# Router softmax exponentials moved to the Scalar engine, expert ranking taken from logits, and the route and experts stages joined in one block

A Trainium2 kernel in raw Bass, reviewed for correctness before it was run.

## The reference

~~~python
import numpy as np
import jax
import jax.numpy as jnp
def _softmax(x, axis=-1):
    return jax.nn.softmax(x, axis=axis)
def _gelu(x):
    return jax.nn.gelu(x, approximate=True)
def _silu(x):
    return jax.nn.silu(x)
def _sigmoid(x):
    return jax.nn.sigmoid(x)
def _layernorm(x, axis=-1, eps=1e-05):
    m = jnp.mean(x, axis=axis, keepdims=True)
    v = jnp.var(x, axis=axis, keepdims=True)
    return (x - m) / jnp.sqrt(v + eps)
def _scatter_add(tgt, idx, src, axis=0):
    return tgt.at[idx].add(src)
def _segment_sum(src, seg, n):
    return jax.ops.segment_sum(src, seg, n)
kernel_name = 'mk_seq_preln_d1_jaxref_r4_e9fa6a'
def setup_inputs(seed: int=0):
    np.random.seed(seed)
    _w = jnp.asarray
    def _L0_attn_setup():
        import jax, jax.numpy as jnp
        import numpy as np
        DIM = 256
        NUM_HEADS = 16
        HEAD_DIM = DIM // NUM_HEADS
        TAU = 1.0
        LAMBDA_JUMP = 0.6
        LAMBDA_LOCAL = 0.4
        MIN_ENTROPY = 0.5
        WINDOW = 3
        EPS = 1e-10
        def local_diffusion_kernel(seq_len, strength, window=WINDOW):
            i = jnp.arange(seq_len)
            d = i[:, None] - i[None, :]
            k = jnp.where(jnp.abs(d) <= window, jnp.exp(-d.astype(jnp.float32) ** 2 / (2.0 * strength ** 2)), 0.0)
            return k / (k.sum(axis=-1, keepdims=True) + EPS)
        key = jax.random.key(seed)
        ks = jax.random.split(key, 9)
        scale = 0.02
        x = jax.random.normal(ks[0], (2, 512, DIM), dtype=jnp.float32)
        Wq = jax.random.normal(ks[1], (DIM, DIM), dtype=jnp.float32) * scale
        bq = jax.random.normal(ks[2], (DIM,), dtype=jnp.float32) * scale
        Wk = jax.random.normal(ks[3], (DIM, DIM), dtype=jnp.float32) * scale
        bk = jax.random.normal(ks[4], (DIM,), dtype=jnp.float32) * scale
        Wv = jax.random.normal(ks[5], (DIM, DIM), dtype=jnp.float32) * scale
        bv = jax.random.normal(ks[6], (DIM,), dtype=jnp.float32) * scale
        Wo = jax.random.normal(ks[7], (DIM, DIM), dtype=jnp.float32) * scale
        bo = jax.random.normal(ks[8], (DIM,), dtype=jnp.float32) * scale
        return {'x': x, 'Wq': Wq, 'bq': bq, 'Wk': Wk, 'bk': bk, 'Wv': Wv, 'bv': bv, 'Wo': Wo, 'bo': bo}
    _L0_attn_in = _L0_attn_setup()
    def _L0_ffn_setup():
        import jax, jax.numpy as jnp
        import numpy as np
        key = jax.random.key(seed)
        ks = jax.random.split(key, 6)
        B, L, D, E = (4, 512, 256, 4)
        H = 4 * D
        x = jax.random.normal(ks[0], (B, L, D), dtype=jnp.float32)
        rW1 = jax.random.normal(ks[1], (D, 2 * D), dtype=jnp.float32) * (2.0 / D) ** 0.5
        rb1 = jnp.zeros((2 * D,), dtype=jnp.float32)
        rW2 = jax.random.normal(ks[2], (2 * D, E), dtype=jnp.float32) * (2.0 / (2 * D)) ** 0.5
        rb2 = jnp.zeros((E,), dtype=jnp.float32)
        We1 = jax.random.normal(ks[3], (E, D, H), dtype=jnp.float32) * (2.0 / D) ** 0.5
        be1 = jnp.zeros((E, H), dtype=jnp.float32)
        We2 = jax.random.normal(ks[4], (E, H, D), dtype=jnp.float32) * (2.0 / H) ** 0.5
        be2 = jnp.zeros((E, D), dtype=jnp.float32)
        return {'x': x, 'rW1': rW1, 'rb1': rb1, 'rW2': rW2, 'rb2': rb2, 'We1': We1, 'be1': be1, 'We2': We2, 'be2': be2}
    _L0_ffn_in = _L0_ffn_setup()
    _d = {'L0_attn_x': _L0_attn_in['x'], 'L0_attn_Wq': _L0_attn_in['Wq'], 'L0_attn_bq': _L0_attn_in['bq'], 'L0_attn_Wk': _L0_attn_in['Wk'], 'L0_attn_bk': _L0_attn_in['bk'], 'L0_attn_Wv': _L0_attn_in['Wv'], 'L0_attn_bv': _L0_attn_in['bv'], 'L0_attn_Wo': _L0_attn_in['Wo'], 'L0_attn_bo': _L0_attn_in['bo'], 'L0_ffn_rW1': _L0_ffn_in['rW1'], 'L0_ffn_rb1': _L0_ffn_in['rb1'], 'L0_ffn_rW2': _L0_ffn_in['rW2'], 'L0_ffn_rb2': _L0_ffn_in['rb2'], 'L0_ffn_We1': _L0_ffn_in['We1'], 'L0_ffn_be1': _L0_ffn_in['be1'], 'L0_ffn_We2': _L0_ffn_in['We2'], 'L0_ffn_be2': _L0_ffn_in['be2']}
    _x0 = _d['L0_attn_x']
    _d['L0_attn_x'] = jax.random.normal(jax.random.fold_in(jax.random.key(seed), 1), (2, 2048, 256), dtype=_x0.dtype)
    del _x0
    return _d
def reference(L0_attn_x, L0_attn_Wq, L0_attn_bq, L0_attn_Wk, L0_attn_bk, L0_attn_Wv, L0_attn_bv, L0_attn_Wo, L0_attn_bo, L0_ffn_rW1, L0_ffn_rb1, L0_ffn_rW2, L0_ffn_rb2, L0_ffn_We1, L0_ffn_be1, L0_ffn_We2, L0_ffn_be2):
    def _L0_attn_ref(x, Wq, bq, Wk, bk, Wv, bv, Wo, bo):
        import jax, jax.numpy as jnp
        import numpy as np
        DIM = 256
        NUM_HEADS = 16
        HEAD_DIM = DIM // NUM_HEADS
        TAU = 1.0
        LAMBDA_JUMP = 0.6
        LAMBDA_LOCAL = 0.4
        MIN_ENTROPY = 0.5
        WINDOW = 3
        EPS = 1e-10
        def local_diffusion_kernel(seq_len, strength, window=WINDOW):
            i = jnp.arange(seq_len)
            d = i[:, None] - i[None, :]
            k = jnp.where(jnp.abs(d) <= window, jnp.exp(-d.astype(jnp.float32) ** 2 / (2.0 * strength ** 2)), 0.0)
            return k / (k.sum(axis=-1, keepdims=True) + EPS)
        B, S, D = x.shape
        H, hd = (NUM_HEADS, HEAD_DIM)
        Q = (x @ Wq.T + bq).reshape(B, S, H, hd).transpose(0, 2, 1, 3)
        K = (x @ Wk.T + bk).reshape(B, S, H, hd).transpose(0, 2, 1, 3)
        V = (x @ Wv.T + bv).reshape(B, S, H, hd).transpose(0, 2, 1, 3)
        scores = jnp.einsum('bhqd,bhkd->bhqk', Q, K) / (TAU * np.sqrt(hd).astype(np.float32))
        A = jax.nn.softmax(scores, axis=-1)
        entropy = -jnp.sum(A * jnp.log(A + EPS), axis=-1, keepdims=True)
        stable = jax.lax.stop_gradient((entropy >= MIN_ENTROPY).astype(A.dtype))
        A = stable * A + (1.0 - stable) * jax.lax.stop_gradient(A)
        L = local_diffusion_kernel(S, LAMBDA_LOCAL)
        A_stable = LAMBDA_JUMP * A + (1.0 - LAMBDA_JUMP) * L[None, None, :, :]
        out = jnp.einsum('bhqk,bhkd->bhqd', A_stable, V)
        out = out.transpose(0, 2, 1, 3).reshape(B, S, D)
        return out @ Wo.T + bo
    def _L0_ffn_ref(x, rW1, rb1, rW2, rb2, We1, be1, We2, be2):
        import jax, jax.numpy as jnp
        import numpy as np
        E = We1.shape[0]
        top_k = min(2, E)
        rh = jax.nn.gelu(x @ rW1 + rb1, approximate=False)
        router_logits = rh @ rW2 + rb2
        router_probs = jax.nn.softmax(router_logits, axis=-1)
        expert_weights, expert_indices = jax.lax.top_k(router_probs, top_k)
        one_hot = jax.nn.one_hot(expert_indices, E, dtype=x.dtype)
        token_mask = one_hot.sum(axis=2)
        combine_w = (one_hot * expert_weights[..., None]).sum(axis=2)
        out = jnp.zeros_like(x)
        for e in range(E):
            xi = x * token_mask[..., e:e + 1]
            h = jax.nn.gelu(xi @ We1[e] + be1[e], approximate=False)
            yo = h @ We2[e] + be2[e]
            out = out + yo * combine_w[..., e:e + 1]
        return out
    x = L0_attn_x
    x = x + _L0_attn_ref(_layernorm(x, axis=-1), L0_attn_Wq, L0_attn_bq, L0_attn_Wk, L0_attn_bk, L0_attn_Wv, L0_attn_bv, L0_attn_Wo, L0_attn_bo)
    x = x + _L0_ffn_ref(_layernorm(x, axis=-1), L0_ffn_rW1, L0_ffn_rb1, L0_ffn_rW2, L0_ffn_rb2, L0_ffn_We1, L0_ffn_be1, L0_ffn_We2, L0_ffn_be2)
    return x
_drawn_inputs = setup_inputs
def setup_inputs(seed=0):
    import zlib
    import numpy as np
    out = dict(_drawn_inputs(seed))
    spreads = {'L0_ffn_rb1': (0.0, 0.1),
     'L0_ffn_rb2': (0.0, 0.1),
     'L0_ffn_be1': (0.0, 0.1),
     'L0_ffn_be2': (0.0, 0.1)}
    factors = {'L0_attn_Wq': 8.0,
     'L0_attn_bq': 22.08,
     'L0_attn_Wk': 8.0,
     'L0_attn_bk': 64.0,
     'L0_attn_bv': 2.794}
    for name, (base, spread) in spreads.items():
        noise = np.random.default_rng([zlib.crc32(name.encode()), seed]).standard_normal(out[name].shape)
        drawn = base * np.exp(spread * noise) if base else spread * noise
        out[name] = jnp.asarray(drawn.astype(out[name].dtype))
    for name, factor in factors.items():
        out[name] = (out[name] * factor).astype(out[name].dtype)
    return out
~~~

## The kernel before

This version passed the check below.

Parts that the change does not touch are left out, as marked.

~~~python
import math
from contextlib import ExitStack
import numpy as np
import concourse.bass as bass
from concourse import mybir
F32 = mybir.dt.float32
F32R = mybir.dt.float32r
BF16 = mybir.dt.bfloat16
ALU = mybir.AluOpType
ACT = mybir.ActivationFunctionType
AXIS = mybir.AxisListType
I32 = mybir.dt.int32
U32 = mybir.dt.uint32
P = 128
BATCH, SEQ, DIM = 2, 2048, 256
HEADS = 16
HD = DIM // HEADS
TOKENS = BATCH * SEQ
TILES = TOKENS // P
BT = 4
BLOCK = BT * P
BLOCKS = TOKENS // BLOCK
BPS = SEQ // BLOCK
ST = SEQ // P
KD = DIM // P
NHEADS = BATCH * HEADS
EXPERTS, HIDDEN, RHID = 4, 1024, 512
MH = HIDDEN // P
MR = RHID // P
JUMP, LOCAL_STRENGTH, WINDOW, EPS = 0.6, 0.4, 3, 1e-10
LN_EPS = 1e-5
PIECES = 2
Q_ROWS, K_ROWS = (0, 1, 0), (0, 0, 1)
STACK = HD * len(Q_ROWS)
SROWS = STACK + PIECES
ROW_TILES = 2
ROW_TILE = P // ROW_TILES
SPLIT = SEQ // ROW_TILES
STACK_ROWS = ROW_TILE + SROWS
STACK_DMAS = 2 * ROW_TILES * len(Q_ROWS)
WIN = P + 2 * WINDOW
BAND = BT * WIN + 2 * WINDOW
LOOK = 20
SHIFT_AT = 13
QUAD = 32
PER_TOKEN = 2
SLOTS = 512
ST_TILES = SLOTS // P
MOE_TILES = PER_TOKEN * TOKENS // SLOTS + EXPERTS - 1
REGION = TOKENS
XS_ROWS = EXPERTS * REGION + SLOTS
GATE_AT, ID_AT, ROW = DIM, DIM + EXPERTS, DIM + 8
CHUNK = 512
W_CHUNKS = 2 * DIM * HIDDEN // (P * CHUNK)
STEPS = TOKENS // SLOTS - 1
# ... lines 56 to 81 left out
def project(nc, ctx, dram, keep):
    def sb(name, shape, dt=F32):
        return ctx.enter_context(nc.sbuf_tensor(name, shape, dt))
    def sem(name):
        return ctx.enter_context(nc.semaphore(name))
# ... lines 87 to 97 left out
    psum = ctx.enter_context(nc.psum_tensor("psum_project", [P, 8, BLOCK], F32))
    ps_t = psum[:, 0:2, :]
    ps_qk = [psum[:, 4 + j, :] for j in range(2 * KD)]
    QK = 2 * KD
# ... lines 102 to 153 left out
    def _(pool):
        nc.gpsimd.memset(half[:], -0.5).then_inc(pool_set, 1)
        nc.gpsimd.memset(v_sb[:, :, 0, :], 0.0).then_inc(pool_set, 1)
        nc.gpsimd.memset(v_sb[:, :, ST + 1, :], 0.0).then_inc(pool_set, 1)
        pool.wait_ge(pool_set, 3)
        with pool.Fori(0, pairs) as i:
            for u in range(2):
                pool.wait_ge(var_ready, 2 * i + u + 1)
                nc.gpsimd.tensor_tensor(rstd[u][:], var[u][:], half[:], ALU.pow).then_inc(rstd_ready, 1)
    @block.vector
    def _(dve):
# ... lines 165 to 258 left out
def attend(nc, ctx, dram, keep):
    def sb(name, shape, dt=F32):
        return ctx.enter_context(nc.sbuf_tensor(name, shape, dt))
    def sem(name):
        return ctx.enter_context(nc.semaphore(name))
# ... lines 264 to 283 left out
    psum = ctx.enter_context(nc.psum_tensor("psum_attend", [P, 8, BLOCK], F32))
# ... lines 285 to 289 left out
    CH = BPS
    CHUNKS = (0, 2, 1, 3)
    SHIFT_DMAS = PIECES * ROW_TILES
# ... lines 293 to 311 left out
    PV_OPEN = 2
    SCORE_ONES = 2 * ROW_TILES
    POOL_SET = SCORE_ONES + 2
    VB = 2
    BANKS = VB * BLOCKS
    SHIFT_HALF = 2 * (ST + 1) + 1
    def v_tiles_before(half):
        return half * TILES // (2 * LOOK)
    BANKS_BEFORE_SHIFT = v_tiles_before(SHIFT_HALF) // 2
# ... lines 321 to 370 left out
    def _(pool):
        for u in range(2):
            for h in range(ROW_TILES):
                row = h * ROW_TILE
                nc.gpsimd.memset(score_k[u][row + QUAD:row + SROWS, :].bitcast(F32), 1.0).then_inc(ones_set, 1)
                pool.wait_ge(ones_set, ROW_TILES * u + h + 1)
        for u in range(2):
            nc.gpsimd.memset(v_ones[u][:], 1.0).then_inc(ones_set, 1)
            pool.wait_ge(ones_set, SCORE_ONES + u + 1)
        nc.gpsimd.memset(heads_sb[:], 1.0).then_inc(o_copied, 1)
        pool.wait_ge(o_copied, 1)
        def stage(n, u):
            nc.gpsimd.tensor_copy(v_ones[u][:, :, 0:HD], v_sb[:, ds(n, 1), 1:ST + 1, :].squeeze(1)
                                  ).then_inc(v_in, 1)
        def add_bias(b):
            for vb in range(VB):
                pool.wait_ge(v_copied, VB * b + vb + 1)
                nc.gpsimd.tensor_tensor(v_tiles(b, vb), v_tiles(b, vb),
                                        bias_v[:].rearrange("p (o h d) -> p o h d", o=1, d=HD)
                                        .broadcast_to([P, 2, HEADS, HD]), ALU.add).then_inc(v_biased, 1)
        with pool.Fori(0, BPS) as b:
            add_bias(b)
# ... lines 393 to 399 left out
        pool.wait_ge(route_in, 16 * 5)
        nc.gpsimd.tensor_copy(w_r1_hi[:], w_r1[:]).then_inc(route_split, 1)
        pool.wait_ge(route_split, 1)
        nc.gpsimd.tensor_tensor(w_r1_lo[:], w_r1[:], w_r1_hi[:].bitcast(F32), ALU.subtract).then_inc(route_split, 1)
        pool.wait_ge(route_split, 2)
        nc.gpsimd.tensor_tensor(x_sb[:], x_sb[:], bias_o[:].unsqueeze(1).broadcast_to([P, TILES, DIM]),
                                ALU.add).then_inc(route_split, 1)
        pool.wait_ge(route_split, 3)
        def split_chunk(n):
            pool.wait_ge(w_in, 16 * (n + 1))
            pool.wait_ge(w_stored, 16 * (n + 1))
            nc.gpsimd.tensor_copy(w_pair[:, 0, :], w_raw[:]).then_inc(w_hi, 1)
            pool.wait_ge(w_hi, n + 1)
            nc.gpsimd.tensor_tensor(w_pair[:, 1, :], w_raw[:], w_pair[:, 0, :].bitcast(F32), ALU.subtract
# ... lines 414 to 422 left out
    def _(dve):
        def maxima(g, t):
            for p in range(2):
                dve.wait_ge(m_ready, 2 * g + p + 1)
                nc.vector.tensor_reduce(part_max[:, t, p:p + 1], ps_m[p].rearrange("q b f -> q (b f)"),
                                        axis=AXIS.X, op=ALU.max).then_inc(m_read, 1)
        def split_shift(m):
            dve.wait_ge(m_read, 2 * ST * (m + 1))
# ... lines 431 to 439 left out
        def normalise(n):
# ... lines 441 to 446 left out
            nc.vector.tensor_tensor(out, tok[:, :, :, 0:HD], inv.unsqueeze(3).broadcast_to([P, BT, BPS, HD]),
                                    ALU.mult).then_inc(tok_used, 1)
        for t in range(ST):
            maxima(t, t)
# ... lines 451 to 615 left out
                    if more_maxima:
                        if kb == 0:
                            pe.wait_ge(tok_copied, n + 1)
                        if kb == SHIFT_AT:
                            pe.wait_ge(shift_copied, n + 2)
                        maxima(g, ahead % ST, mu, 1)
        twice(pe, pairs, body)
        pe.wait_ge(tok_copied, NHEADS)
        transpose_heads(NHEADS)
def route(nc, ctx, dram, keep):
    def sb(name, shape, dt=F32):
        return ctx.enter_context(nc.sbuf_tensor(name, shape, dt))
    def sem(name):
        return ctx.enter_context(nc.semaphore(name))
    x_sb, v_sb, o_sb, ident, jump = (keep[n] for n in ("x", "v", "o", "ident", "jump"))
    w_o, w_r1_hi, w_r1_lo, w_r2, b_r1 = (keep[n] for n in ("w_o", "w_r1_hi", "w_r1_lo", "w_r2", "b_r1"))
    chosen, table = keep["chosen"], keep["table"]
    XROWS = 4
    band = sb("band", [P, BAND])
    half = sb("half_route", [P, BT])
    euler = sb("euler", [P, BT, EXPERTS])
    o_st = sb("o_st", [P, BT, DIM])
    v_st = sb("v_st", [P, BT, DIM])
    v_halo = sb("v_halo", [P, DIM])
    attnT = sb("attnT", [P, KD, BLOCK])
    stats = sb("stats_route", [P, BT, 6])
    mv = sb("mv_route", [P, BT, 2])
    var = sb("var_route", [P, BT])
    rstd = sb("rstd_route", [P, BT])
    xrow = [sb(f"xrow{u}", [P, BT, ROW]) for u in range(XROWS)]
    xT_hi, xT_lo = (sb(n, [P, KD, BLOCK], F32R) for n in ("route_xT_hi", "route_xT_lo"))
    rh = sb("rh", [P, MR, BLOCK])
    logitsT = sb("logitsT", [P, BLOCK])
    b_r2 = sb("b_r2", [P, EXPERTS])
    before = sb("before", [P, 2, EXPERTS, EXPERTS])
    numbers = sb("numbers", [P, 2 * EXPERTS + STEPS + 2 * MOE_TILES])
    ids = sb("ids", [P, TILES])
    counting = sb("counting", [P, 2, P])
    cuts = np.cumsum([0, EXPERTS, STEPS, MOE_TILES, EXPERTS, MOE_TILES])
    regions, full_tiles, tile_at, expert_at, tile_slots = (numbers[:, int(a):int(b)] for a, b in zip(cuts, cuts[1:]))
    logits = sb("logits", [P, BT, EXPERTS])
    top = sb("top", [P, BT])
    prob = sb("prob", [P, BT, EXPERTS])
    beaten = sb("beaten", [P, BT, EXPERTS, EXPERTS])
    level = sb("level", [P, BT, EXPERTS, EXPERTS])
    rank = sb("rank", [P, BT, EXPERTS])
    mask = sb("mask", [P, BT, EXPERTS])
    pick = sb("pick", [P, PER_TOKEN, BT, EXPERTS])
    place = sb("place", [P, BT, EXPERTS])
    free_slot = sb("free_slot", [P, EXPERTS])
    picked = sb("picked", [P, PER_TOKEN, BT, EXPERTS])
    slot = sb("slot", [P, PER_TOKEN, BT])
# ... lines 668 to 678 left out
    psum = ctx.enter_context(nc.psum_tensor("psum_route", [P, 8, BLOCK], F32))
# ... lines 680 to 683 left out
    CELLS = BT * EXPERTS
    ps_place, ps_total = ps_a[0][:, 0:CELLS], ps_a[0][:, CELLS:CELLS + EXPERTS]
    half_set, consts_in = sem("half_set"), sem("route_consts_in")
    band_in, staged = sem("band_in"), sem("staged")
    a_ready = [sem(f"a_ready{m}") for m in range(KD)]
    a_copied = [sem(f"a_copied{m}") for m in range(KD)]
    o_ready, residual = sem("o_ready"), sem("residual")
    stat_step, var_ready, rstd_ready = sem("stat_step"), sem("route_var"), sem("route_rstd")
    xn_ready, t_ready, hi_ready, lo_ready = (sem(n) for n in ("route_xn", "route_t", "hi_ready", "lo_ready"))
    r_ready = [sem(f"r_ready{m}") for m in range(MR)]
    rh_ready = [sem(f"rh_ready{m}") for m in range(MR)]
    lg_ready, lg_copied, lg_tr, lg_read = (sem(n) for n in ("lg_ready", "lg_copied", "lg_tr", "lg_read"))
    gate_step, shifted, exp_ready, mask_ready = (sem(n) for n in ("gate_step", "shifted", "exp_ready", "mask_ready"))
    place_ready, place_read, slot_ready = sem("place_ready"), sem("place_read"), sem("slot_ready")
    scattered, residual_out, first_weights, table_ready = (
        keep[n] for n in ("scattered", "residual_out", "first_weights", "table_ready"))
    CONSTS, SETS = 5, 2 + XROWS
    SCATTERS = PER_TOKEN * BT
    block = ctx.enter_context(nc.Block())
    @block.sync
    def _(sp):
        def all_partitions(name, pattern):
            return dram[name].rearrange(pattern, o=1).partition_broadcast(P)
        def load_band(i):
            if i > 0:
                sp.wait_ge(a_ready[KD - 1], i)
            sp.dma_start(band[:], dram["band"][i % BPS]).then_inc(band_in, 16)
        def store_residual(i):
# ... lines 712 to 715 left out
        for dst, src in ((b_r2[:], all_partitions("rb2", "(o e) -> o e")),
                         (before[:], all_partitions("before", "(o c) e j -> o c e j")),
                         (numbers[:], all_partitions("numbers", "(o n) -> o n")),
                         (ids[:], dram["ids"]), (counting[:], dram["counting"])):
            sp.dma_start(dst, src).then_inc(consts_in, 16)
        for i in range(1, BLOCKS):
            load_band(i)
            store_residual(i - 1)
        sp.wait_ge(staged, BLOCKS)
        sp.dma_start(keep["w"][0][:].bitcast(F32), dram["w_split"][0:W_CHUNKS].rearrange("c p s f -> p c s f")
                     ).then_inc(first_weights, 16)
        store_residual(BLOCKS - 1)
    @block.gpsimd
    def _(pool):
        nc.gpsimd.memset(half[:], -0.5).then_inc(half_set, 1)
        nc.gpsimd.memset(euler[:], math.e).then_inc(half_set, 1)
        for u in range(XROWS):
            nc.gpsimd.memset(xrow[u][:, :, ID_AT:ROW], 0.0).then_inc(half_set, 1)
        pool.wait_ge(half_set, SETS)
        def invert(i):
            pool.wait_ge(var_ready, i + 1)
            nc.gpsimd.tensor_tensor(rstd[:], var[:], half[:], ALU.pow).then_inc(rstd_ready, 1)
        def exponentials(i):
            pool.wait_ge(shifted, i + 1)
            nc.gpsimd.tensor_tensor(prob[:], euler[:], prob[:], ALU.pow).then_inc(exp_ready, 1)
        def scatter(i):
            if i == 0:
                pool.wait_ge(keep["pads_in"], 16 * (NHEADS + 1))
            pool.wait_ge(slot_ready, i + 1)
            for c in range(PER_TOKEN):
                for t in range(BT):
                    at = slot_at[i % 2][:, c * BT + t:c * BT + t + 1]
                    nc.gpsimd.indirect_dma_start(dram["xs"], bass.IndirectOffsetOnAxis(ap=at, axis=0),
                                                 xrow[i % XROWS][:, t, :], None).then_inc(scattered[i % 2], 16)
        invert(0)
        for i in range(BLOCKS):
            if i + 1 < BLOCKS:
                invert(i + 1)
            if i >= 1:
                exponentials(i - 1)
            if i >= 2:
                scatter(i - 2)
        scatter(BLOCKS - 2)
        exponentials(BLOCKS - 1)
        scatter(BLOCKS - 1)
    @block.scalar
    def _(act):
        def stage(i):
            heads, kt = (i // BPS) * HEADS, (i % BPS) * BT
            if i > 0:
                act.wait_ge(a_ready[KD - 1], i)
            def tiles(src, at, n):
                return src[:, heads:heads + HEADS, at:at + n, :].rearrange("p h t d -> p t h d")
            def to(dst):
# ... lines 770 to 776 left out
        def copy_heads(i):
            for m in range(KD):
                act.wait_ge(a_ready[m], i + 1)
                if m == 0 and i > 0:
                    act.wait_ge(o_ready, i)
                nc.scalar.activation(attnT[:, m, :], ps_a[m], ACT.Copy).then_inc(a_copied[m], 1)
        def copy_hi(i):
            act.wait_ge(t_ready, i + 1)
            nc.scalar.activation(xT_hi[:], ps_t, ACT.Copy).then_inc(hi_ready, 1)
        for i in range(3):
            stage(i)
            copy_heads(i)
            if i == 1:
                copy_hi(0)
        for i in range(BLOCKS):
            for m in range(MR):
                act.wait_ge(r_ready[m], i + 1)
                nc.scalar.activation(rh[:, m, :], ps_r[m % 2], ACT.Gelu, bias=b_r1[:, m:m + 1]
                                     ).then_inc(rh_ready[m], 1)
            if i + 1 < BLOCKS:
                copy_hi(i + 1)
            act.wait_ge(lg_ready, i + 1)
            nc.scalar.activation(logitsT[:], ps_r[0], ACT.Copy).then_inc(lg_copied, 1)
            if i + 3 < BLOCKS:
                stage(i + 3)
                copy_heads(i + 3)
    @block.vector
    def _(dve):
        done = [0]
        per_token = [P, BT, EXPERTS]
        versus = [P, BT, EXPERTS, EXPERTS]
        per_pick = [P, PER_TOKEN, BT, EXPERTS]
        per_tile = [P, MOE_TILES, EXPERTS]
        pairwise = [P, EXPERTS, EXPERTS]
        dve.wait_ge(half_set, SETS)
        dve.wait_ge(consts_in, 16 * CONSTS)
        def small(instruction):
            instruction.then_inc(gate_step, 1)
            done[0] += 1
            dve.wait_ge(gate_step, done[0])
        def read_logits(i):
            dve.wait_ge(lg_tr, i + 1)
            nc.vector.tensor_reduce(logits[:], ps_r[1].rearrange("p (c j e) -> p c e j", c=BT, j=MR)[:, :, 0:EXPERTS, :],
                                    axis=AXIS.X, op=ALU.add).then_inc(lg_read, 1)
        def gate(i):
            dve.wait_ge(lg_read, i + 1)
            small(nc.vector.tensor_tensor(logits[:], logits[:], b_r2[:].unsqueeze(1).broadcast_to(per_token), ALU.add))
            small(nc.vector.tensor_reduce(top[:], logits[:], axis=AXIS.X, op=ALU.max))
            nc.vector.tensor_tensor(prob[:], logits[:], top[:].unsqueeze(2).broadcast_to(per_token), ALU.subtract
                                    ).then_inc(shifted, 1)
            dve.wait_ge(exp_ready, i + 1)
            small(nc.vector.tensor_reduce(top[:], prob[:], axis=AXIS.X, op=ALU.add))
            small(nc.vector.reciprocal(top[:], top[:]))
            small(nc.vector.tensor_tensor(prob[:], prob[:], top[:].unsqueeze(2).broadcast_to(per_token), ALU.mult))
            p_j, p_e = prob[:].unsqueeze(2).broadcast_to(versus), prob[:].unsqueeze(3).broadcast_to(versus)
            for c, (scratch, op) in enumerate(((beaten[:], ALU.is_gt), (level[:], ALU.is_ge))):
                small(nc.vector.tensor_tensor(scratch, p_j, p_e, op))
                small(nc.vector.tensor_tensor(scratch, scratch, before[:, c].unsqueeze(1).broadcast_to(versus),
                                              ALU.mult))
            small(nc.vector.tensor_tensor(beaten[:], beaten[:], level[:], ALU.add))
            small(nc.vector.tensor_reduce(rank[:], beaten[:], axis=AXIS.X, op=ALU.add))
            small(nc.vector.tensor_scalar(mask[:], rank[:], 1.5, None, ALU.is_lt))
            nc.vector.tensor_scalar(pick[:, 0], rank[:], 0.5, None, ALU.is_lt).then_inc(mask_ready, 1)
            dve.wait_ge(mask_ready, i + 1)
            small(nc.vector.tensor_tensor(pick[:, 1], mask[:], pick[:, 0], ALU.subtract))
            small(nc.vector.tensor_tensor(xrow[i % XROWS][:, :, GATE_AT:GATE_AT + EXPERTS], prob[:], mask[:],
                                          ALU.mult))
        def give_slots(i):
            dve.wait_ge(place_ready, i + 1)
            before_block = (regions if i == 0 else free_slot[:])
            small(nc.vector.tensor_tensor(place[:], ps_place.rearrange("p (t e) -> p t e", t=BT),
                                          before_block.unsqueeze(1).broadcast_to(per_token), ALU.add))
            nc.vector.tensor_tensor(free_slot[:], ps_total, before_block, ALU.add).then_inc(place_read, 1)
            dve.wait_ge(place_read, i + 1)
            small(nc.vector.tensor_tensor(picked[:], pick[:], place[:].unsqueeze(1).broadcast_to(per_pick), ALU.mult))
            small(nc.vector.tensor_reduce(slot[:], picked[:], axis=AXIS.X, op=ALU.add))
            if i >= 2:
                dve.wait_ge(scattered[i % 2], 16 * SCATTERS * (i // 2))
            nc.vector.tensor_copy(slot_at[i % 2][:], slot[:].rearrange("p c t -> p (c t)")).then_inc(slot_ready, 1)
        def tabulate():
            small(nc.vector.tensor_tensor(count[:], free_slot[:], regions, ALU.subtract))
            small(nc.vector.tensor_tensor(over[:], count[:].unsqueeze(2).broadcast_to([P, EXPERTS, STEPS]),
                                          full_tiles.unsqueeze(1).broadcast_to([P, EXPERTS, STEPS]), ALU.is_gt))
            small(nc.vector.tensor_reduce(tiles_of[:], over[:], axis=AXIS.X, op=ALU.add))
            small(nc.vector.tensor_scalar_add(tiles_of[:], tiles_of[:], 1.0))
            small(nc.vector.tensor_tensor(earlier[:], before[:, 1], tiles_of[:].unsqueeze(1).broadcast_to(pairwise),
                                          ALU.mult))
            small(nc.vector.tensor_reduce(first_tile[:], earlier[:], axis=AXIS.X, op=ALU.add))
            small(nc.vector.memset(reached[:], 0.0))
            small(nc.vector.tensor_tensor(reached[:, :, 0:EXPERTS], tile_at.unsqueeze(2).broadcast_to(per_tile),
                                          first_tile[:].unsqueeze(1).broadcast_to(per_tile), ALU.is_ge))
            small(nc.vector.tensor_tensor(chosen[:], reached[:, :, 0:EXPERTS], reached[:, :, 1:EXPERTS + 1],
                                          ALU.subtract))
            small(nc.vector.scalar_tensor_tensor(shift_of[:], first_tile[:], -float(SLOTS), regions, ALU.mult, ALU.add))
            small(nc.vector.tensor_tensor(by_expert[:], chosen[:], shift_of[:].unsqueeze(1).broadcast_to(per_tile),
                                          ALU.mult))
            small(nc.vector.tensor_reduce(start_of[:], by_expert[:], axis=AXIS.X, op=ALU.add))
            small(nc.vector.tensor_tensor(start_of[:], start_of[:], tile_slots, ALU.add))
            small(nc.vector.tensor_scalar_min(start_of[:], start_of[:], float(EXPERTS * REGION)))
            small(nc.vector.tensor_copy(table[:, 0, :], start_of[:]))
            small(nc.vector.tensor_tensor(by_expert[:], chosen[:], expert_at.unsqueeze(1).broadcast_to(per_tile),
                                          ALU.mult))
            small(nc.vector.tensor_reduce(expert_of[:], by_expert[:], axis=AXIS.X, op=ALU.add))
            nc.vector.tensor_copy(table[:, 1, :], expert_of[:]).then_inc(table_ready, 1)
        def normalise(i):
            tiles = slice(i * BT, (i + 1) * BT)
            row = xrow[i % XROWS]
            dve.wait_ge(o_ready, i + 1)
            nc.vector.tensor_tensor(x_sb[:, tiles, :].rearrange("p t f -> p (t f)"),
                                    ps_w.rearrange("p b f -> p (b f)"),
                                    x_sb[:, tiles, :].rearrange("p t f -> p (t f)"), ALU.add).then_inc(residual, 1)
            dve.wait_ge(residual, i + 1)
            for t in range(BT):
# ... lines 890 to 897 left out
            if i >= 2:
                read_logits(i - 2)
            if i >= XROWS:
                dve.wait_ge(scattered[i % 2], 16 * SCATTERS * (i // 2 - 1))
            nc.vector.tensor_copy(row[:, :, ID_AT], ids[:, tiles])
            dve.wait_ge(rstd_ready, i + 1)
            for t in range(BT):
                last = nc.vector.tensor_scalar(row[:, t, 0:DIM], x_sb[:, i * BT + t, :],
                                               mv[:, t, 0:1], rstd[:, t:t + 1], ALU.subtract, ALU.mult)
            last.then_inc(xn_ready, 1)
        normalise(0)
        for i in range(BLOCKS):
            dve.wait_ge(hi_ready, i + 1)
            nc.vector.tensor_tensor(xT_lo[:], ps_t, xT_hi[:].bitcast(F32), ALU.subtract).then_inc(lo_ready, 1)
            if i >= 2:
                give_slots(i - 2)
            if i + 1 < BLOCKS:
                normalise(i + 1)
            else:
                read_logits(i - 1)
            if i >= 1:
                gate(i - 1)
        give_slots(BLOCKS - 2)
        read_logits(BLOCKS - 1)
        gate(BLOCKS - 1)
        give_slots(BLOCKS - 1)
        tabulate()
    @block.tensor
    def _(pe):
        def heads(i):
            pe.wait_ge(band_in, 16 * (i + 1))
            pe.wait_ge(staged, i + 1)
            if i >= 4:
                pe.wait_ge(place_read, i - 3)
            for m in range(KD):
# ... lines 933 to 995 left out
        def count_slots(i):
            pe.wait_ge(mask_ready, i + 1)
            pe.wait_ge(a_copied[0], min(i + 4, BLOCKS))
            if i > 0:
                pe.wait_ge(place_read, i)
            cells = mask[:].rearrange("p t e -> p (t e)")
            nc.tensor.matmul(ps_place, counting[:, 0, :], cells, start=True, stop=False)
            for t in range(1, BT):
# ... lines 1004 to 1020 left out
            if i >= 1:
                transpose_logits(i - 1)
            if i + 2 < BLOCKS:
                heads(i + 2)
            router(i)
        count_slots(BLOCKS - 2)
        router_logits(BLOCKS - 1)
        transpose_logits(BLOCKS - 1)
        count_slots(BLOCKS - 1)
def experts(nc, ctx, dram, keep):
    def sb(name, shape, dt=F32):
        return ctx.enter_context(nc.sbuf_tensor(name, shape, dt))
    def sem(name):
        return ctx.enter_context(nc.semaphore(name))
    LAG, PS_H, H, HALVES = 2, 2, 2, 4
    TURN = 4
    ident, w, chosen, table = (keep[n] for n in ("ident", "w", "chosen", "table"))
    xs = [sb(f"xs{u}", [P, BT, ROW]) for u in range(2)]
    biases = [sb(f"biases{u}", [P, MH + DIM]) for u in range(2)]
# ... lines 1040 to 1048 left out
    psum = ctx.enter_context(nc.psum_tensor("psum_experts", [P, 8, BLOCK], F32))
    ps_h = [psum[:, c, :] for c in range(PS_H)]
    ps_x = psum[:, 2:4, :]
    ps_y = [psum[:, 4 + 2 * u:6 + 2 * u, :] for u in range(2)]
    scattered, residual_out, first_weights, table_ready = (
        keep[n] for n in ("scattered", "residual_out", "first_weights", "table_ready"))
    xs_in = [sem(f"xs_in{u}") for u in range(2)]
    biases_in = [sem(f"biases_in{u}") for u in range(2)]
    w1_in = [sem(f"w1_in{u}") for u in range(2)]
    w2_in = [sem(f"w2_in{u}") for u in range(2)]
    x_tr, x_hi, x_lo = sem("x_tr"), sem("x_hi"), sem("x_lo")
    prepared, prep_step = sem("prepared"), sem("prep_step")
    h_ready, gelu_done, hi_ready, lo_ready, h_used = (
        sem(n) for n in ("h_ready", "gelu_done", "h_hi_ready", "h_lo_ready", "h_used"))
    y_read, y_gated, y_summed = (sem(n) for n in ("y_read", "y_gated", "y_summed"))
    rows_set, gathered, out_stored = sem("rows_set"), sem("gathered"), sem("out_stored")
    W1 = W_CHUNKS // 2
    SCATTERS = PER_TOKEN * BT * BLOCKS // 2
    block = ctx.enter_context(nc.Block())
    @block.sync
    def _(sp):
        for u in range(2):
            sp.wait_ge(scattered[u], 16 * SCATTERS)
        for i in range(MOE_TILES):
            u = i % 2
            if i == 0:
                start, expert = 0, 0
            else:
                sp.wait_ge(table_ready, 1)
                start = sp.value_load(table[0:1, 0, i:i + 1], min_val=0, max_val=EXPERTS * REGION)
                expert = sp.value_load(table[0:1, 1, i:i + 1], min_val=0, max_val=EXPERTS - 1)
# ... lines 1080 to 1092 left out
                sp.dma_start(w[u][:, W1:].bitcast(F32),
                             dram["w_split"][ds(expert * W_CHUNKS + W1, W_CHUNKS - W1)].rearrange("c p s f -> p c s f")
                             ).then_inc(w2_in[u], 16)
            if i >= 2:
                sp.wait_ge(gelu_done, MH * (i - 1))
                sp.wait_ge(y_read, i - 1)
            sp.dma_start(biases[u][:], dram["be"][ds(expert, 1)].squeeze(0)).then_inc(biases_in[u], 16)
    @block.gpsimd
    def _(pool):
        for u in range(2):
            nc.gpsimd.memset(rows[u][:], 0.0).then_inc(rows_set, 1)
        pool.wait_ge(rows_set, 2)
        pool.wait_ge(residual_out, 16 * BLOCKS)
        for i in range(MOE_TILES):
            u = i % 2
            pool.wait_ge(prepared, i + 1)
            if i >= 1:
                pool.wait_ge(out_stored, 16 * BT * i)
            for t in range(BT):
                nc.gpsimd.indirect_dma_start(rows[u][:, t, :], None, dram["out"],
                                             bass.IndirectOffsetOnAxis(ap=token[u][:, t:t + 1], axis=0),
                                             bounds_check=TOKENS - 1, oob_is_err=False).then_inc(gathered, 16)
            pool.wait_ge(y_summed, i + 1)
            for t in range(BT):
                nc.gpsimd.indirect_dma_start(dram["out"],
                                             bass.IndirectOffsetOnAxis(ap=token[u][:, t:t + 1], axis=0),
                                             y[u][:, t, :], None,
                                             bounds_check=TOKENS - 1, oob_is_err=False).then_inc(out_stored, 16)
        pool.wait_ge(out_stored, 16 * BT * MOE_TILES)
    @block.scalar
    def _(act):
        def split_x(i):
# ... lines 1125 to 1141 left out
    def _(dve):
        def split_x(i):
            dve.wait_ge(x_hi, i + 1)
            hi, lo = xT[i % 2]
            nc.vector.tensor_tensor(lo[:], ps_x, hi[:].bitcast(F32), ALU.subtract).then_inc(x_lo, 1)
        def prepare(i):
            u = i % 2
# ... lines 1149 to 1154 left out
            dve.wait_ge(prep_step, 2 * i + 1)
            nc.vector.tensor_reduce(gate[u][:], gates[u][:], axis=AXIS.X, op=ALU.add).then_inc(prep_step, 1)
            nc.vector.tensor_copy(token[u][:], xs[u][:, :, ID_AT]).then_inc(prepared, 1)
        def halves(i, m):
# ... lines 1159 to 1164 left out
            nc.vector.tensor_tensor(h_lo[m % HALVES][:], h[m % H][:], h_hi[m % HALVES][:].bitcast(F32),
                                    ALU.subtract).then_inc(lo_ready, 1)
        def add_bias(i):
            u = i % 2
# ... lines 1169 to 1171 left out
            nc.vector.tensor_tensor(y[u][:], ps_y[u].rearrange("p b (t f) -> p (b t) f", f=DIM),
                                    biases[u][:, MH:].unsqueeze(1).broadcast_to([P, BT, DIM]), ALU.add
                                    ).then_inc(y_read, 1)
        def weigh(i):
            u = i % 2
            dve.wait_ge(y_read, i + 1)
# ... lines 1178 to 1180 left out
        def accumulate(i):
            u = i % 2
            dve.wait_ge(y_gated, i + 1)
            dve.wait_ge(gathered, 16 * BT * (i + 1))
            nc.vector.tensor_tensor(y[u][:], y[u][:], rows[u][:], ALU.add).then_inc(y_summed, 1)
        split_x(0)
        prepare(0)
# ... lines 1188 to 1261 left out
def program(nc, dram):
    with ExitStack() as whole:
        def sb(name, shape, dt=F32):
            return whole.enter_context(nc.sbuf_tensor(name, shape, dt))
        def sem(name):
            return whole.enter_context(nc.semaphore(name))
        keep = {
            "x": sb("x_sb", [P, TILES, DIM]), "ident": sb("ident_sb", [P, P]), "jump": sb("jump_sb", [P, P]),
            "chosen": sb("chosen", [P, MOE_TILES, EXPERTS]), "table": sb("table", [P, 2, MOE_TILES], I32),
            "w_stored": sem("w_stored"), "pads_in": sem("pads_in"), "scattered": [sem(f"scattered{u}") for u in range(2)],
            "residual_out": sem("residual_out"), "first_weights": sem("first_weights"), "table_ready": sem("table_ready"),
        }
        dram["qk_pieces"] = nc.dram_tensor("qk_pieces", (2, NHEADS, HD, PIECES, SEQ), F32, kind="Internal").ap()
        dram["w_split"] = nc.dram_tensor("w_split", (EXPERTS * W_CHUNKS, P, 2, CHUNK), F32, kind="Internal").ap()
        dram["xs"] = nc.dram_tensor("xs", (XS_ROWS, ROW), F32, kind="Internal").ap()
        with ExitStack() as tokens:
            def token_sb(name, shape, dt=F32):
                return tokens.enter_context(nc.sbuf_tensor(name, shape, dt))
# ... lines 1280 to 1284 left out
            with ExitStack() as heads:
                def head_sb(name, shape, dt=F32):
                    return heads.enter_context(nc.sbuf_tensor(name, shape, dt))
# ... lines 1288 to 1290 left out
                    keep[n] = head_sb(n, [STACK_ROWS, toks], F32R)
                keep["w_v"] = head_sb("w_v", [P, KD, DIM])
                keep["bias_v"] = head_sb("bias_v", [P, DIM])
                keep["xnT"] = keep["o"][:, 1:NHEADS + 1].rearrange("p (b k h) t d -> p b k (h t d)", b=BLOCKS, k=KD)
                for stage in (project, attend):
                    with ExitStack() as ctx:
                        stage(nc, ctx, dram, keep)
            keep["w"] = [token_sb(f"w{u}", [P, W_CHUNKS, 2, CHUNK], F32R) for u in range(2)]
            token_sb("o_end", [P, NHEADS * (ST + 2) * HD + (NHEADS + 1) * ST * HD - 4 * W_CHUNKS * CHUNK])
            with ExitStack() as ctx:
                route(nc, ctx, dram, keep)
            with ExitStack() as ctx:
                experts(nc, ctx, dram, keep)
def local_band():
    q, t = np.arange(SEQ)[:, None], np.arange(SEQ)[None, :]
    d = (q - t).astype(np.float32)
    k = np.where(np.abs(d) <= WINDOW, np.exp(-d ** 2 / np.float32(2.0 * LOCAL_STRENGTH ** 2)), np.float32(0))
    k = k / (k.sum(-1, keepdims=True, dtype=np.float32) + np.float32(EPS))
    k = (np.float32(1.0 - JUMP) * k).astype(np.float32)
    padded = np.zeros((SEQ + 2 * P, SEQ + 2 * P), np.float32)
    padded[P:-P, P:-P] = k
    band = np.zeros((BPS, P, BAND), np.float32)
# ... lines 1313 to 1322 left out
def kernel(**inputs):
    import concourse.bacc as bacc
    from concourse.bass_utils import run_bass_kernel_spmd
    a = {n.split("_", 2)[2]: np.asarray(v) for n, v in inputs.items() if n.startswith("L0_attn_")}
    f = {n.split("_", 2)[2]: np.asarray(v) for n, v in inputs.items() if n.startswith("L0_ffn_")}
    eye = np.eye(P, dtype=np.float32)
    j, e = np.arange(EXPERTS)[None, :], np.arange(EXPERTS)[:, None]
    pads = np.zeros((SLOTS, ROW), np.float32)
    pads[:, ID_AT] = TOKENS
    we1 = f["We1"].reshape(EXPERTS, KD, P, HIDDEN // CHUNK, CHUNK).transpose(0, 1, 3, 2, 4)
    we2 = f["We2"].reshape(EXPERTS, MH * DIM // CHUNK, CHUNK // DIM, P, DIM).transpose(0, 1, 3, 2, 4)
    we = np.concatenate([we1.reshape(EXPERTS, -1, P, CHUNK), we2.reshape(EXPERTS, -1, P, CHUNK)], axis=1)
    be = np.zeros((EXPERTS, P, MH + DIM), np.float32)
    be[:, :, :MH] = f["be1"].reshape(EXPERTS, MH, P).transpose(0, 2, 1)
# ... lines 1337 to 1357 left out
    dram = {n: nc.dram_tensor(f"in_{n}", v.shape, mybir.dt.from_np(v.dtype), kind="ExternalInput").ap()
            for n, v in arrays.items()}
    dram["out"] = nc.dram_tensor("out", (TOKENS, DIM), F32, kind="ExternalOutput").ap()
# ... lines 1361 to 1364 left out
~~~

## The change

The change moves the router softmax exponentials from a GpSimd `pow` to a Scalar engine `Exp`. The Vector engine's gate is split so that ranking and masks come straight from `below_top`, the logits minus their maximum, while `weigh` later turns the exponentials into gate weights. `route` and `experts` now share one block, so the experts stage can start without the barrier between the two stages. GpSimd waits for `table_ready` and all scatters before it clears `rows`, which lies in memory that the route stage has given up.

~~~diff
--- before.py
+++ after.py
@@ -1,5 +1,4 @@
-import math
 from contextlib import ExitStack
 import numpy as np
 import concourse.bass as bass
 from concourse import mybir
@@ -621,9 +620,9 @@
                         maxima(g, ahead % ST, mu, 1)
         twice(pe, pairs, body)
         pe.wait_ge(tok_copied, NHEADS)
         transpose_heads(NHEADS)
-def route(nc, ctx, dram, keep):
+def route(nc, ctx, dram, keep, block):
     def sb(name, shape, dt=F32):
         return ctx.enter_context(nc.sbuf_tensor(name, shape, dt))
     def sem(name):
         return ctx.enter_context(nc.semaphore(name))
@@ -632,9 +631,8 @@
     chosen, table = keep["chosen"], keep["table"]
     XROWS = 4
     band = sb("band", [P, BAND])
     half = sb("half_route", [P, BT])
-    euler = sb("euler", [P, BT, EXPERTS])
     o_st = sb("o_st", [P, BT, DIM])
     v_st = sb("v_st", [P, BT, DIM])
     v_halo = sb("v_halo", [P, DIM])
     attnT = sb("attnT", [P, KD, BLOCK])
@@ -654,8 +652,9 @@
     cuts = np.cumsum([0, EXPERTS, STEPS, MOE_TILES, EXPERTS, MOE_TILES])
     regions, full_tiles, tile_at, expert_at, tile_slots = (numbers[:, int(a):int(b)] for a, b in zip(cuts, cuts[1:]))
     logits = sb("logits", [P, BT, EXPERTS])
     top = sb("top", [P, BT])
+    below_top = sb("below_top", [P, BT, EXPERTS])
     prob = sb("prob", [P, BT, EXPERTS])
     beaten = sb("beaten", [P, BT, EXPERTS, EXPERTS])
     level = sb("level", [P, BT, EXPERTS, EXPERTS])
     rank = sb("rank", [P, BT, EXPERTS])
@@ -696,11 +695,10 @@
     gate_step, shifted, exp_ready, mask_ready = (sem(n) for n in ("gate_step", "shifted", "exp_ready", "mask_ready"))
     place_ready, place_read, slot_ready = sem("place_ready"), sem("place_read"), sem("slot_ready")
     scattered, residual_out, first_weights, table_ready = (
         keep[n] for n in ("scattered", "residual_out", "first_weights", "table_ready"))
-    CONSTS, SETS = 5, 2 + XROWS
+    CONSTS, SETS = 5, 1 + XROWS
     SCATTERS = PER_TOKEN * BT
-    block = ctx.enter_context(nc.Block())
     @block.sync
     def _(sp):
         def all_partitions(name, pattern):
             return dram[name].rearrange(pattern, o=1).partition_broadcast(P)
@@ -727,18 +725,14 @@
         store_residual(BLOCKS - 1)
     @block.gpsimd
     def _(pool):
         nc.gpsimd.memset(half[:], -0.5).then_inc(half_set, 1)
-        nc.gpsimd.memset(euler[:], math.e).then_inc(half_set, 1)
         for u in range(XROWS):
             nc.gpsimd.memset(xrow[u][:, :, ID_AT:ROW], 0.0).then_inc(half_set, 1)
         pool.wait_ge(half_set, SETS)
         def invert(i):
             pool.wait_ge(var_ready, i + 1)
             nc.gpsimd.tensor_tensor(rstd[:], var[:], half[:], ALU.pow).then_inc(rstd_ready, 1)
-        def exponentials(i):
-            pool.wait_ge(shifted, i + 1)
-            nc.gpsimd.tensor_tensor(prob[:], euler[:], prob[:], ALU.pow).then_inc(exp_ready, 1)
         def scatter(i):
             if i == 0:
                 pool.wait_ge(keep["pads_in"], 16 * (NHEADS + 1))
             pool.wait_ge(slot_ready, i + 1)
@@ -750,15 +744,12 @@
         invert(0)
         for i in range(BLOCKS):
             if i + 1 < BLOCKS:
                 invert(i + 1)
-            if i >= 1:
-                exponentials(i - 1)
             if i >= 2:
                 scatter(i - 2)
-        scatter(BLOCKS - 2)
-        exponentials(BLOCKS - 1)
-        scatter(BLOCKS - 1)
+        for i in range(BLOCKS - 2, BLOCKS):
+            scatter(i)
     @block.scalar
     def _(act):
         def stage(i):
             heads, kt = (i // BPS) * HEADS, (i % BPS) * BT
@@ -782,8 +773,11 @@
                 nc.scalar.activation(attnT[:, m, :], ps_a[m], ACT.Copy).then_inc(a_copied[m], 1)
         def copy_hi(i):
             act.wait_ge(t_ready, i + 1)
             nc.scalar.activation(xT_hi[:], ps_t, ACT.Copy).then_inc(hi_ready, 1)
+        def exponentials(i):
+            act.wait_ge(shifted, i + 1)
+            nc.scalar.activation(prob[:], below_top[:], ACT.Exp).then_inc(exp_ready, 1)
         for i in range(3):
             stage(i)
             copy_heads(i)
             if i == 1:
@@ -796,11 +790,14 @@
             if i + 1 < BLOCKS:
                 copy_hi(i + 1)
             act.wait_ge(lg_ready, i + 1)
             nc.scalar.activation(logitsT[:], ps_r[0], ACT.Copy).then_inc(lg_copied, 1)
+            if i >= 1:
+                exponentials(i - 1)
             if i + 3 < BLOCKS:
                 stage(i + 3)
                 copy_heads(i + 3)
+        exponentials(BLOCKS - 1)
     @block.vector
     def _(dve):
         done = [0]
         per_token = [P, BT, EXPERTS]
@@ -821,25 +818,27 @@
         def gate(i):
             dve.wait_ge(lg_read, i + 1)
             small(nc.vector.tensor_tensor(logits[:], logits[:], b_r2[:].unsqueeze(1).broadcast_to(per_token), ALU.add))
             small(nc.vector.tensor_reduce(top[:], logits[:], axis=AXIS.X, op=ALU.max))
-            nc.vector.tensor_tensor(prob[:], logits[:], top[:].unsqueeze(2).broadcast_to(per_token), ALU.subtract
+            nc.vector.tensor_tensor(below_top[:], logits[:], top[:].unsqueeze(2).broadcast_to(per_token), ALU.subtract
                                     ).then_inc(shifted, 1)
+            dve.wait_ge(shifted, i + 1)
+            by_j, by_e = below_top[:].unsqueeze(2).broadcast_to(versus), below_top[:].unsqueeze(3).broadcast_to(versus)
+            for c, (scratch, op) in enumerate(((beaten[:], ALU.is_gt), (level[:], ALU.is_ge))):
+                small(nc.vector.tensor_tensor(scratch, by_j, by_e, op))
+                small(nc.vector.tensor_tensor(scratch, scratch, before[:, c].unsqueeze(1).broadcast_to(versus),
+                                              ALU.mult))
+            small(nc.vector.tensor_tensor(beaten[:], beaten[:], level[:], ALU.add))
+            small(nc.vector.tensor_reduce(rank[:], beaten[:], axis=AXIS.X, op=ALU.add))
+            nc.vector.tensor_scalar(mask[:], rank[:], 1.5, None, ALU.is_lt).then_inc(mask_ready, 1)
+            small(nc.vector.tensor_scalar(pick[:, 0], rank[:], 0.5, None, ALU.is_lt))
+            dve.wait_ge(mask_ready, i + 1)
+            small(nc.vector.tensor_tensor(pick[:, 1], mask[:], pick[:, 0], ALU.subtract))
+        def weigh(i):
             dve.wait_ge(exp_ready, i + 1)
             small(nc.vector.tensor_reduce(top[:], prob[:], axis=AXIS.X, op=ALU.add))
             small(nc.vector.reciprocal(top[:], top[:]))
             small(nc.vector.tensor_tensor(prob[:], prob[:], top[:].unsqueeze(2).broadcast_to(per_token), ALU.mult))
-            p_j, p_e = prob[:].unsqueeze(2).broadcast_to(versus), prob[:].unsqueeze(3).broadcast_to(versus)
-            for c, (scratch, op) in enumerate(((beaten[:], ALU.is_gt), (level[:], ALU.is_ge))):
-                small(nc.vector.tensor_tensor(scratch, p_j, p_e, op))
-                small(nc.vector.tensor_tensor(scratch, scratch, before[:, c].unsqueeze(1).broadcast_to(versus),
-                                              ALU.mult))
-            small(nc.vector.tensor_tensor(beaten[:], beaten[:], level[:], ALU.add))
-            small(nc.vector.tensor_reduce(rank[:], beaten[:], axis=AXIS.X, op=ALU.add))
-            small(nc.vector.tensor_scalar(mask[:], rank[:], 1.5, None, ALU.is_lt))
-            nc.vector.tensor_scalar(pick[:, 0], rank[:], 0.5, None, ALU.is_lt).then_inc(mask_ready, 1)
-            dve.wait_ge(mask_ready, i + 1)
-            small(nc.vector.tensor_tensor(pick[:, 1], mask[:], pick[:, 0], ALU.subtract))
             small(nc.vector.tensor_tensor(xrow[i % XROWS][:, :, GATE_AT:GATE_AT + EXPERTS], prob[:], mask[:],
                                           ALU.mult))
         def give_slots(i):
             dve.wait_ge(place_ready, i + 1)
@@ -916,11 +915,13 @@
             else:
                 read_logits(i - 1)
             if i >= 1:
                 gate(i - 1)
+                weigh(i - 1)
         give_slots(BLOCKS - 2)
         read_logits(BLOCKS - 1)
         gate(BLOCKS - 1)
+        weigh(BLOCKS - 1)
         give_slots(BLOCKS - 1)
         tabulate()
     @block.tensor
     def _(pe):
@@ -1026,9 +1027,9 @@
         count_slots(BLOCKS - 2)
         router_logits(BLOCKS - 1)
         transpose_logits(BLOCKS - 1)
         count_slots(BLOCKS - 1)
-def experts(nc, ctx, dram, keep):
+def experts(nc, ctx, dram, keep, block):
     def sb(name, shape, dt=F32):
         return ctx.enter_context(nc.sbuf_tensor(name, shape, dt))
     def sem(name):
         return ctx.enter_context(nc.semaphore(name))
@@ -1063,9 +1064,8 @@
     y_read, y_gated, y_summed = (sem(n) for n in ("y_read", "y_gated", "y_summed"))
     rows_set, gathered, out_stored = sem("rows_set"), sem("gathered"), sem("out_stored")
     W1 = W_CHUNKS // 2
     SCATTERS = PER_TOKEN * BT * BLOCKS // 2
-    block = ctx.enter_context(nc.Block())
     @block.sync
     def _(sp):
         for u in range(2):
             sp.wait_ge(scattered[u], 16 * SCATTERS)
@@ -1098,8 +1098,11 @@
                 sp.wait_ge(y_read, i - 1)
             sp.dma_start(biases[u][:], dram["be"][ds(expert, 1)].squeeze(0)).then_inc(biases_in[u], 16)
     @block.gpsimd
     def _(pool):
+        pool.wait_ge(table_ready, 1)
+        for u in range(2):
+            pool.wait_ge(scattered[u], 16 * SCATTERS)
         for u in range(2):
             nc.gpsimd.memset(rows[u][:], 0.0).then_inc(rows_set, 1)
         pool.wait_ge(rows_set, 2)
         pool.wait_ge(residual_out, 16 * BLOCKS)
@@ -1296,12 +1299,12 @@
                     with ExitStack() as ctx:
                         stage(nc, ctx, dram, keep)
             keep["w"] = [token_sb(f"w{u}", [P, W_CHUNKS, 2, CHUNK], F32R) for u in range(2)]
             token_sb("o_end", [P, NHEADS * (ST + 2) * HD + (NHEADS + 1) * ST * HD - 4 * W_CHUNKS * CHUNK])
-            with ExitStack() as ctx:
-                route(nc, ctx, dram, keep)
-            with ExitStack() as ctx:
-                experts(nc, ctx, dram, keep)
+            with nc.Block() as block:
+                for stage in (route, experts):
+                    with ExitStack() as ctx:
+                        stage(nc, ctx, dram, keep, block)
 def local_band():
     q, t = np.arange(SEQ)[:, None], np.arange(SEQ)[None, :]
     d = (q - t).astype(np.float32)
     k = np.where(np.abs(d) <= WINDOW, np.exp(-d ** 2 / np.float32(2.0 * LOCAL_STRENGTH ** 2)), np.float32(0))
~~~

## The check

The check is the build for the chip, then a run in the instruction-level simulator with its race detector on. The run must end, and the outputs must be finite and agree with the reference within bounds. The ways it can end:

A. it passes
B. a data race: two accesses to the same memory (SBUF, PSUM or DRAM) that nothing orders, a PSUM bank conflict among them
C. a semaphore race: a wait that different increments can meet, or an increment or clear that is not ordered with a wait and can change what the wait sees
D. deadlock or hang: instructions wait on each other for ever, whether the build finds the cycle, the simulator stops, or the run times out
E. NaN or inf turns up in an output or on the way
F. wrong values: finite, but they differ from the reference by more than the check allows
G. a read of memory that was never written or still holds another tile's data, or an access out of bounds
H. the build refuses the kernel: no space, an operand or instruction that the hardware rules do not allow, or a check of the builder such as low-precision accumulation
I. the chip stops the program with an error

## The review, before the run

**Memory reused across the joined stages.** Route's SBUF and PSUM are released and handed to experts with no barrier, so every early experts write needs its own order.

- SP waits for both `scattered[u]` at `16 * SCATTERS` = 512. Route supplies 4 blocks × 8 scatters × 16 = 512 on each.
- The last scatter follows `slot_ready` 8, hence `give_slots(7)`, hence all route work on PE, ACT and Pool. Only `tabulate` may still run on the released memory.
- Taking allocation in code order, `xs[0]` covers words 0–1056 and `biases[0]` 2112–2376. These overlie `band`, `half`, `o_st` and `v_st`, all finished by then.
- `tabulate` uses `before`, `numbers`, `free_slot` and its scratch, about words 12750–13710.
- Pool's `rows` memset waits `table_ready` and both `scattered`, which together cover every route access to the released memory.
- Later SP loads into `xs[1]` and `w[1]` wait for `table_ready`.
- `xT[0]` hi, written by ACT, is ordered behind `scattered` through `xs_in` and `x_tr`, but not behind `tabulate`. It is safe if it is allocated soon after `biases`; its declaration is hidden. Placed last, it would reach `before` and `numbers`.
- `h`, `h_hi`, `h_lo` and `y` all follow `x_lo`, which DVE issues after `tabulate`.

**PSUM.** Experts first writes banks 2–3 after `xs_in[0]`. The last route PSUM reads are in `give_slots(7)`, before `scattered`. `tabulate` reads no PSUM.

**Semaphores.** Route's semaphores leave their stack while the block is open. If their numbers were reissued uncleared, or cleared outside the engines' order, `x_tr` or `xs_in` could start above zero. No shown line settles this. Signals that cross the stages live in `keep`, and the names are distinct. Two function bodies per engine in one block must also be accepted. This is the weakest ground.

**Deadlock through the new ACT wait.** `weigh(i-1)`, at the end of DVE trip i, needs `exponentials(i-1)`. ACT reaches that after `lg_ready` ≥ i+1, which is `router_logits(i)` in PE trip i+1.

- Before it, PE needs at most `mask_ready` ≥ i, `place_read` ≥ i-1 and the transposes of block i+1. `gate(i-1)`, `give_slots(i-2)` and `normalise(i+1)` supply these, all ahead of `weigh(i-1)` on DVE.
- `mask_ready` no longer depends on the exponentials, so no cycle closes.
- `heads(i+3)` waits `place_read` ≥ i, from DVE trip i+1. It comes after `transpose_logits(i)`, hence after `lg_copied`, and ACT runs the exponentials before `copy_heads(i+3)`.
- At the end, `exponentials(6)` runs in ACT trip 7 and `exponentials(7)` after the loop. `shifted` and `exp_ready` each reach 8.

**Small buffers.**
- `below_top`: `gate(i+1)` rewrites it after `weigh(i)` waited on `exp_ready` i+1.
- `prob`: ACT rewrites it after `shifted` i+2, which DVE signals after `weigh(i)`.
- `top`: its read is closed by `dve.wait_ge(shifted, i + 1)` before `weigh` overwrites it.
- `mask`: `give_slots(i)` waits `place_ready` before `gate(i+1)` rewrites it. `pick` is consumed there too.
- Gates land in `xrow` before `give_slots(i)` signals `slot_ready`.
- `SETS` = 1 + 4 matches the five remaining memsets.

**Numerics.** Ranking by logits orders as ranking by probabilities does, with fewer rounding ties. The Trainium skill, "ScalarE: Activation LUTs", gives measured exp error up to 165 ULP, about 1e-5 relative, harmless in a gate weight. The maximum is subtracted, so there is no overflow. Switching Gelu and Exp tables costs time only.

**Other.** Removing `import math` is safe if no hidden line uses it; `math.e` was the only visible use. No new read of unwritten memory appears.

Least trust: the release of route's semaphores and SBUF inside the shared block.

A 0.63, B 0.11, C 0.10, D 0.04, E 0.01, F 0.03, G 0.01, H 0.06, I 0.01

Forecast: A.

## The result

The version passed the check. It also gave the right result on a Trainium2 chip.

## An earlier try

An earlier version of this change failed with a data race:

~~~text
RaceCondition: Single-core race (core 0)
WRITE(rows0) without proper synchronization with prior op READ(numbers) which is DVE instruction #1627, but this WRITE is only synchronized with DVE instructions through #1626.
Prior Instruction I-6137 : DVE TensorTensor out=[dt.float32@count_set:[[4, 128], [1, 4]]] in=[dt.float32@free_slot_set:[[4, 128], [1, 4]], dt.float32@numbers_set:[[53, 128], [1, 4]]] op=AluOpType.subtract  update:S[gate_step]++1
Current Instruction I-7839 :  PL Memset out=[dt.float32@rows0_set:[[1024, 128], [1, 1024]]] mode=Const constant=0  update:S[rows_set]++1
~~~

From that version to this one:

~~~diff
--- before.py
+++ after.py
@@ -1093,18 +1093,21 @@
                 sp.dma_start(w[u][:, W1:].bitcast(F32),
                              dram["w_split"][ds(expert * W_CHUNKS + W1, W_CHUNKS - W1)].rearrange("c p s f -> p c s f")
                              ).then_inc(w2_in[u], 16)
             if i >= 2:
                 sp.wait_ge(gelu_done, MH * (i - 1))
                 sp.wait_ge(y_read, i - 1)
             sp.dma_start(biases[u][:], dram["be"][ds(expert, 1)].squeeze(0)).then_inc(biases_in[u], 16)
     @block.gpsimd
     def _(pool):
+        pool.wait_ge(table_ready, 1)
+        for u in range(2):
+            pool.wait_ge(scattered[u], 16 * SCATTERS)
         for u in range(2):
             nc.gpsimd.memset(rows[u][:], 0.0).then_inc(rows_set, 1)
         pool.wait_ge(rows_set, 2)
         pool.wait_ge(residual_out, 16 * BLOCKS)
         for i in range(MOE_TILES):
             u = i % 2
             pool.wait_ge(prepared, i + 1)
             if i >= 1:
                 pool.wait_ge(out_stored, 16 * BT * i)
~~~

## Why

**Experts memory over route memory.** With one block for both stages, Pool goes from `scatter(BLOCKS - 1)` straight into the experts body. The earlier try shows what that cost. It lacked the three new Pool lines and failed on `WRITE(rows0)` against `READ(numbers)`.

The prior instruction, with `count_set` out and `free_slot_set` and `numbers_set` in, is the first line of `tabulate`: `small(nc.vector.tensor_tensor(count[:], free_slot[:], regions, ALU.subtract))`. Pool's last wait on the Vector engine in route was `pool.wait_ge(slot_ready, i + 1)` in the last scatter. That increment is on the `slot_at` copy ending `give_slots(BLOCKS - 1)`, just before `tabulate`, which fits "only synchronized with DVE instructions through #1626". So `rows0` lay over `numbers`, and all of `tabulate` was unordered with the memset.

`pool.wait_ge(table_ready, 1)` closes this. `table_ready` is raised by the last instruction of `tabulate`, and the intermediate steps each pass through `small`, which waits. The version with this wait passed.

The two `scattered` waits went in together with it. They order the memset after the scatter DMAs, which read `xrow` and use `slot_at`: 4 blocks × 8 scatters × 16 = 512, and the wait is 16 × 32 = 512. No run separates them from `table_ready`, so whether they are needed is not settled.

**SP's early loads.** SP waits for both `scattered[u]` before its first load and for `table_ready` before every later trip. The first loads may overlap `tabulate` in time; the passing run reported no race there.

**Order of Exp on ACT.** In trip i, `exponentials(i - 1)` stands before `stage(i + 3)` and `copy_heads(i + 3)`. That order matters. On DVE, `weigh(i - 1)` ends trip i and `give_slots(i - 1)` comes in trip i+1. On PE, `heads(i + 3)` waits for `place_read` ≥ i, which `give_slots(i - 1)` raises.

If Exp stood after `copy_heads(i + 3)`, ACT would wait for `a_ready` from `heads(i + 3)`. PE would wait for `give_slots(i - 1)`, and DVE would sit before it in `weigh(i - 1)`, waiting for that Exp. This cycle exists for i from 1 to 4 (not run).

**A separate `below_top`.** The ranking reads `below_top` while ACT may already be writing `prob`. Had Exp been written in place, ACT's write would have been unordered with the `is_gt` and `is_ge` reads (not run). `dve.wait_ge(exp_ready, i + 1)` in `weigh(i)` keeps the next gate from overwriting `below_top` early. `shifted`, raised after the previous `weigh`, keeps ACT off `prob`.

**The wait on `shifted` inside DVE.** `dve.wait_ge(shifted, i + 1)` orders the subtract before the compares and before `weigh` reuses `top`. The Trainium skill's VectorE page says that the drain alone does not make a same-engine read-after-write safe.

**Counts and masks.** `SETS` = 1 + 4 matches one `half` memset and four `xrow` memsets; left at 6, Pool and DVE would wait for ever (not run). `mask_ready` moved to the `mask` instruction, which `count_slots` reads. `pick[:, 0]` is covered by `small`.

**Not settled.** The pass shows that the release of route's semaphores inside the open block did no harm here, but not by what mechanism. The placement of `xT` and `slot_at` is in lines left out.

## On a chip

This version also gave the right result on a Trainium2 chip, so nothing about its values is left open for that run. A right result there does not by itself prove every access ordered; for that the evidence is the simulator's race detector. The time spent switching between the Gelu and Exp tables, which the Trainium skill's "ScalarE: Activation LUTs" page puts at about 2.7 µs per switch to another set, was not shown.

## The review in hindsight

The forecast was right. The step that decided it was tracing early experts writes back to route's last accesses, and noting that after the last scatter "Only `tabulate` may still run". It then found that `rows` waits for `table_ready`. The earlier try failed at exactly that spot, on `numbers`, which the review had listed among the buffers `tabulate` uses.

The ACT analysis also named the point that matters: the exponentials run before `copy_heads(i+3)`. It did not say that the opposite order would close a cycle.

The closing line named route's semaphores and SBUF together, and B got 0.11 against 0.10 for C. The semaphore paragraph called its own subject the weakest ground, while the failure on record, in the earlier try, was in the reused SBUF. In its line on the memset the review took `table_ready` and `scattered` as one pair, though an earlier point had said that the last scatter leaves only `tabulate` running. The question it left open about `xT[0]` depended on a hidden declaration; the run reported no race there.

## What to carry to other kernels

When a boundary between two stages is removed, list for each engine and DMA queue the first write of the new stage into each reused buffer, and find the last access of the old stage to that memory on every engine and DMA queue. A wait that covers the final data handoff may stop one instruction short of a tail such as a table computation. When work moves to an in-order engine, place it by what stands behind it in that engine's stream, and follow each later wait back to see whether it needs the moved work.
